# A change to a kernel

A Trainium2 kernel in raw Bass. Each change is traced through the code before it is run; then its result is given, and at the end why.

## The inputs

From the reference program:

~~~python
kernel_name = 'mk_gnn_preln_d2_gnn_r32_9a7814'
~~~

The reference program's inputs, by name, type and shape:

~~~text
x: float32 [50000, 128]
src: int32 [25000]
dst: int32 [25000]
edge_attr_128: float32 [25000, 128]
L0_gnn_W: float32 [128, 128]
L0_gnn_b: float32 [128]
L0_gnn_eps: float32 [1]
L1_gnn_u: float32 [16, 128]
L1_gnn_W1: float32 [128, 512]
L1_gnn_b1: float32 [128]
L1_gnn_W2: float32 [128, 384]
L1_gnn_b2: float32 [128]
~~~

## The kernel

This version passes the check below. Parts that the changes do not touch are left out, as marked.

~~~python
from contextlib import ExitStack
import concourse.bass as bass
from concourse import mybir
ALU = mybir.AluOpType
ACT = mybir.ActivationFunctionType
AX = mybir.AxisListType
F32 = mybir.dt.float32
I32 = mybir.dt.int32
P = 128
ROWS = 4
BATCH = P * ROWS
PAIR = 2 * P
UNROLL = 4
BAND_BELOW = 2
BAND_ABOVE = 2
LN_EPS = 1e-5
class Plan:
    def __init__(self, count, dense0=None, edge0=None):
        self.count, self.dense0, self.edge0 = count, dense0, edge0
        ends = [b + count for b in (dense0, edge0) if b is not None]
        self.steps = max(ends)
    def has_dense(self, s):
        return self.dense0 is not None and self.dense0 <= s < self.dense0 + self.count
# ... lines 24 to 34 left out
        self.plan, self.turn, self.slot, self.known = plan, turn, slot, known
    def at(self, offset):
        s = self.slot + offset
        return Step(self.plan, self.turn + s // UNROLL, s % UNROLL, self.known + offset)
# ... lines 39 to 59 left out
def count_before(step, start, per=1):
    return (step.number - start) * per
# ... lines 62 to 83 left out
def gnn_kernel(nc, x, src, dst, edge_attr, W0, b0, eps, u, W1, b1, W2, b2, out):
    N, D = x.shape
    E = src.shape[0]
    assert D == P
    n_batch = -(-N // BATCH)
    n_pair = -(-E // PAIR)
# ... lines 90 to 94 left out
    tail_edges = E - (n_pair - 1) * PAIR
    assert P < tail_edges < PAIR
    pad_edges = n_pair * PAIR - E
    DUMPS = 4
    assert n_pair % 2 == 0
    x1_dram = nc.dram_tensor("x1_scratch", (N + DUMPS * P, D), F32, kind="Internal").ap()
    agg_dram = nc.dram_tensor("agg_scratch", (N + DUMPS * P, D), F32, kind="Internal").ap()
    dst_dram = nc.dram_tensor("dst_padded", (n_pair * PAIR,), I32, kind="Internal").ap()
    src_dram = nc.dram_tensor("src_padded", (n_pair * PAIR,), I32, kind="Internal").ap()
    with ExitStack() as ctx:
        def sb(name, shape, dt=F32):
            return ctx.enter_context(nc.sbuf_tensor(name, shape, dt))
        def sem(name):
            return ctx.enter_context(nc.semaphore(name))
        ident = sb("ident", [P, P])
        later = sb("later", [P, PAIR])
        ones_row = sb("ones_row", [1, P])
        w0_node = sb("w0_node", [P, P])
        w0_edge = sb("w0_edge", [P, P])
        w1T = sb("w1T", [P, 4, P])
        w2T = sb("w2T", [P, 3, P])
        c1_row = sb("c1_row", [1, 2, P])
        c2_fill = sb("c2_fill", [P, ROWS, P])
        eps_ln = sb("eps_ln", [P, 1])
# ... lines 119 to 122 left out
        fast = sb("fast", [1, 1], I32)
        landed = sb("landed", [1, n_pair], I32)
        X = sb("X", [P, UNROLL, 8, P])
        H = sb("H", [P, 2, 8, P])
# ... lines 127 to 130 left out
        sd = sb("sd", [P, 2, 8])
# ... lines 132 to 138 left out
        node_out = sb("node_out", [P, 2, ROWS, P])
# ... lines 140 to 142 left out
        b0_row = agg_in[0:1, 0, :, :]
# ... lines 144 to 148 left out
        bank = [ctx.enter_context(nc.psum_tensor(f"bank{i}", [P, 4, P], F32)) for i in range(8)]
        w1_in, w2_in = hT, eT
        pair_i = [X[0:n_pair, 0, 0:2, :].bitcast(I32), X[0:n_pair, 0, 2:4, :].bitcast(I32)]
        pair_f = [X[0:n_pair, 1, 0:2, :], X[0:n_pair, 1, 2:4, :]]
        equal = eT[:, :, :].rearrange("p (q c) d -> p q (c d)", q=2)
        u_col = sb("u_col", [P, 1])
        u_wide = H[:, 0, 0, :]
        eps_col = sb("eps_col", [P, 1])
        brow = H[0:1, 1, 0:2, :]
        pad_dst = sb("pad_dst", [1, pad_edges], I32)
        pad_src = sb("pad_src", [1, pad_edges], I32)
        dump_i = sb("dump_i", [P, DUMPS], I32)
        dump_f = sb("dump_f", [P, DUMPS])
        base_i = sb("base_i", [P, 1], I32)
        base_f = sb("base_f", [P, 1])
        least_f = H[0:1, 1, 2, 0:n_pair]
        overlap = H[0:1, 1, 3, 0:n_pair]
        extreme = H[0:1, 1, 4:6, 0:n_pair]
        least_i = H[0:1, 1, 6, 0:n_pair].bitcast(I32)
        bound = sb("bound", [P, 4])
        ok = sb("ok", [P, 1])
        ones_col = sb("ones_col", [P, 1])
        zero_row = H[:, 0, 1, :]
        with ExitStack() as setup:
            def ssem(name):
                return ctx.enter_context(nc.semaphore(name))
            weights_in = ssem("weights_in")
            rows_in = ssem("rows_in")
            pads_ready = ssem("pads_ready")
            padded = ssem("padded")
            pairs_in = ssem("pairs_in")
            dump_zeroed = ssem("dump_zeroed")
            consts = ssem("consts")
            dve_consts = ssem("dve_consts")
            pairs_f = ssem("pairs_f")
            turned = ssem("turned")
            w_ready = ssem("w_ready")
            biased = ssem("biased")
            chain = ssem("chain")
            counted = ssem("counted")
            table_link = ssem("table_link")
            block = setup.enter_context(nc.Block())
            @block.sync
            def _(sp):
                sp.dma_start(w1_in[:, :, :], W1.rearrange("o (c k) -> o c k", c=4)).then_inc(weights_in, 16)
                sp.dma_start(w2_in[:, 0:3, :], W2.rearrange("o (c k) -> o c k", c=3)).then_inc(weights_in, 16)
                sp.dma_start(w0_edge[:, :], W0).then_inc(weights_in, 16)
                with nc.allow_non_contiguous_dma(reason="one vector, a number to a partition"):
                    sp.dma_start(u_col[:, :], u[0:1, :].rearrange("a d -> d a")).then_inc(weights_in, 16)
                sp.dma_start(eps_col[:, :], eps.rearrange("(a d) -> a d", a=1).partition_broadcast(P)).then_inc(weights_in, 16)
                for r in range(ROWS):
                    sp.dma_start(b0_row[:, r, :], b0.rearrange("(a d) -> a d", a=1)).then_inc(rows_in, 16)
                sp.dma_start(brow[:, 0, :], b1.rearrange("(a d) -> a d", a=1)).then_inc(rows_in, 16)
                sp.dma_start(brow[:, 1, :], b2.rearrange("(a d) -> a d", a=1)).then_inc(rows_in, 16)
                sp.dma_start(dst_dram[0:E], dst).then_inc(padded, 16)
                sp.dma_start(src_dram[0:E], src).then_inc(padded, 16)
                sp.wait_ge(pads_ready, 2)
                sp.dma_start(dst_dram[E:n_pair * PAIR], pad_dst[0:1, :]).then_inc(padded, 16)
                sp.dma_start(src_dram[E:n_pair * PAIR], pad_src[0:1, :]).then_inc(padded, 16)
                sp.wait_ge(padded, 64)
                for t, of in enumerate((src_dram, dst_dram)):
                    sp.dma_start(pair_i[t], of.rearrange("(q h e) -> q h e", h=2, e=P)).then_inc(pairs_in, 16)
                sp.wait_ge(dve_consts, 4)
                for h in range(DUMPS):
                    sp.dma_start(x1_dram[N + h * P:N + (h + 1) * P, :], zero_row).then_inc(dump_zeroed, 16)
                for h in range(DUMPS):
                    sp.dma_start(agg_dram[N + h * P:N + (h + 1) * P, :], zero_row).then_inc(dump_zeroed, 16)
                sp.wait_ge(dump_zeroed, 2 * DUMPS * 16)
            @block.gpsimd
            def _(pool):
                nc.gpsimd.iota(pad_dst[:, :], pattern=[[1, pad_edges]], base=N + DUMPS * P - pad_edges,
                               channel_multiplier=0).then_inc(pads_ready, 1)
                nc.gpsimd.memset(pad_src[:, :], 0).then_inc(pads_ready, 1)
                nc.gpsimd.iota(dump_i[:, :], pattern=[[P, DUMPS]], base=N, channel_multiplier=1).then_inc(consts, 1)
                nc.gpsimd.iota(base_i[:, :], pattern=[[0, 1]], base=0, channel_multiplier=BATCH).then_inc(consts, 1)
                nc.gpsimd.iota(least_i[:, 0::2], pattern=[[32, n_pair // 2]], base=-32, channel_multiplier=0)
                nc.gpsimd.iota(least_i[:, 1::2], pattern=[[32, n_pair // 2]], base=0,
                               channel_multiplier=0).then_inc(consts, 1)
                pool.wait_ge(dve_consts, 2)
                nc.gpsimd.affine_select(out=ident[:, :], in_=ident[:, :], compare_op=ALU.not_equal, fill=1.0,
                                        base=0, pattern=[[-1, P]], channel_multiplier=1).then_inc(consts, 1)
                nc.gpsimd.affine_select(out=later[:, :], in_=later[:, :], compare_op=ALU.is_gt, fill=0.0,
                                        base=0, pattern=[[1, PAIR]], channel_multiplier=-1).then_inc(consts, 1)
            @block.tensor
            def _(pe):
                pe.wait_ge(consts, 5)
                pe.wait_ge(weights_in, 80)
                for c in range(4):
                    nc.tensor.transpose(bank[0][:, c, :], w1_in[:, c, :], ident[:, :])
                for c in range(3):
                    last = nc.tensor.transpose(bank[1][:, c, :], w2_in[:, c, :], ident[:, :])
                last.then_inc(turned, 1)
                pe.wait_ge(pairs_f, 2)
                for t in range(2):
                    for h in range(2):
                        last = nc.tensor.transpose(bank[2][:, 2 * t + h, 0:n_pair], pair_f[t][:, h, :],
                                                   ident[0:n_pair, 0:n_pair])
                last.then_inc(turned, 1)
                pe.wait_ge(chain, 4)
                for m in range(2):
                    last = nc.tensor.transpose(bank[4][0:1, 1 + m, 0:n_pair], bound[0:n_pair, m:m + 1],
                                               ident[0:n_pair, 0:n_pair])
                last.then_inc(turned, 1)
                pe.wait_ge(w_ready, 3)
                pe.wait_ge(rows_in, 16 * (ROWS + 2))
                pe.wait_ge(dve_consts, 5)
                for c, wu in enumerate((w1T[:, 3, :], w2T[:, 2, :])):
                    nc.tensor.matmul(bank[3][:, c, :], u_wide, wu, start=True, stop=False)
                    last = nc.tensor.matmul(bank[3][:, c, :], ones_row[:, :], brow[:, c, :], start=False, stop=True)
                last.then_inc(biased, 1)
                pe.wait_ge(chain, 6)
                nc.tensor.matmul(bank[5][0:1, 0, 0:1], ok[0:n_pair, :], ones_col[0:n_pair, :],
                                 start=True, stop=True).then_inc(counted, 1)
            @block.vector
            def _(dve):
                nc.vector.memset(ident[:, :], 0.0).then_inc(dve_consts, 1)
                nc.vector.memset(later[:, :], 1.0).then_inc(dve_consts, 1)
                nc.vector.memset(ones_col[:, :], 1.0).then_inc(dve_consts, 1)
                nc.vector.memset(zero_row, 0.0).then_inc(dve_consts, 1)
                nc.vector.memset(ones_row[:, :], 1.0).then_inc(dve_consts, 1)
                nc.vector.memset(eps_ln[:, :], LN_EPS).then_inc(dve_consts, 1)
                dve.wait_ge(pairs_in, 32)
                for t in range(2):
                    nc.vector.tensor_copy(pair_f[t], pair_i[t]).then_inc(pairs_f, 1)
                dve.wait_ge(consts, 5)
                nc.vector.tensor_copy(dump_f[:, :], dump_i[:, :]).then_inc(chain, 1)
                nc.vector.tensor_copy(base_f[:, :], base_i[:, :]).then_inc(chain, 1)
                dve.wait_ge(pairs_f, 2)
                nc.vector.tensor_reduce(bound[0:n_pair, 0:1], pair_f[1], AX.XY, ALU.max).then_inc(chain, 1)
                nc.vector.tensor_reduce(bound[0:n_pair, 1:2], pair_f[1], AX.XY, ALU.min).then_inc(chain, 1)
                dve.wait_ge(chain, 4)
                nc.vector.tensor_scalar(bound[0:n_pair, 2:3], bound[0:n_pair, 0:1], base_f[0:n_pair, :],
                                        float((BAND_ABOVE + 1) * BATCH), ALU.subtract, ALU.is_lt).then_inc(chain, 1)
                dve.wait_ge(chain, 5)
                nc.vector.tensor_scalar(bound[0:n_pair, 3:4], bound[0:n_pair, 1:2], base_f[0:n_pair, :],
                                        float(-BAND_BELOW * BATCH), ALU.subtract, ALU.is_ge).then_inc(w_ready, 1)
                dve.wait_ge(w_ready, 1)
                nc.vector.tensor_tensor(ok[0:n_pair, :], bound[0:n_pair, 2:3], bound[0:n_pair, 3:4],
                                        ALU.mult).then_inc(chain, 1)
                dve.wait_ge(weights_in, 80)
                nc.vector.tensor_scalar(u_wide, zero_row, u_col[:, :], None, ALU.add).then_inc(w_ready, 1)
                nc.vector.tensor_scalar(eps_col[:, :], eps_col[:, :], 1.0, None, ALU.add).then_inc(chain, 1)
                dve.wait_ge(turned, 1)
                nc.vector.tensor_copy(w1T[:, :, :], bank[0][:, :, :])
                nc.vector.tensor_copy(w2T[:, :, :], bank[1][:, 0:3, :]).then_inc(w_ready, 1)
                dve.wait_ge(chain, 7)
                nc.vector.tensor_scalar(w0_node[:, :], w0_edge[:, :], eps_col[:, :], None, ALU.mult)
                dve.wait_ge(turned, 2)
                for t in range(2):
                    for h in range(2):
                        nc.vector.tensor_copy(index[:, :, 2 * t + h], bank[2][:, 2 * t + h, 0:n_pair])
                for h in range(2):
                    last = nc.vector.tensor_copy(dst_f[:, :, h], bank[2][:, 2 + h, 0:n_pair])
                last.then_inc(chain, 1)
                dve.wait_ge(chain, 8)
                for d in range(DUMPS):
                    of = (slice(None), slice(d // 2, None, 2), d % 2)
                    nc.vector.tensor_scalar(to_dump[of], dst_f[of], -1.0, dump_f[:, d:d + 1], ALU.mult, ALU.add)
                dve.wait_ge(turned, 3)
                nc.vector.tensor_copy(extreme, bank[4][0:1, 1:3, 0:n_pair]).then_inc(table_link, 1)
                nc.vector.tensor_copy(least_f, least_i).then_inc(table_link, 1)
                dve.wait_ge(table_link, 2)
                nc.vector.tensor_tensor(overlap[:, 1:], extreme[:, 1, 1:], extreme[:, 0, 0:n_pair - 1],
                                        ALU.is_le).then_inc(table_link, 1)
                dve.wait_ge(table_link, 3)
                nc.vector.scalar_tensor_tensor(out=landed[:, 1:], in0=overlap[:, 1:], scalar=32.0, in1=least_f[:, 1:],
                                               op0=ALU.mult, op1=ALU.add)
                dve.wait_ge(biased, 1)
                for r in range(2):
                    nc.vector.tensor_copy(c1_row[:, r, :], bank[3][0:1, 0, :])
                for r in range(ROWS):
                    nc.vector.tensor_copy(c2_fill[:, r, :], bank[3][:, 1, :])
                dve.wait_ge(counted, 1)
                nc.vector.tensor_scalar(fast[:, :], bank[5][0:1, 0, 0:1], float(n_pair) - 0.5, None,
                                        ALU.is_ge).then_inc(chain, 1)
                dve.wait_ge(chain, 9)
        def node_rows(table, step):
            if step.last_batch:
                rows = table[N - tail_nodes:N, :].rearrange("(p r) d -> p r d", r=tail_rows)
                return rows, tail_parts, tail_rows
            rows = table[bass.ds(step.batch * BATCH, BATCH), :].rearrange("(p r) d -> p r d", r=ROWS)
            return rows, P, ROWS
# ... lines 331 to 335 left out
        def layer_phase(name, second, fast_plan, slow_plan, fill=False):
            with ExitStack() as scope:
                def psem(what, of=None):
                    key = f"{of or layer}_{what}"
                    if key not in semaphores:
                        semaphores[key] = ctx.enter_context(nc.semaphore(key))
# ... lines 342 to 371 left out
                z_link = psem("z_link")
                node_out_ready = psem("node_out_ready")
# ... lines 374 to 378 left out
                def wait_scattered(eng, step, e0):
                    eng.wait_ge(scattered[(step.known - e0) % 2], uses_in_two(step, e0) * 32)
                def wait_all_scattered(eng):
                    for parity in range(2):
                        eng.wait_ge(scattered[parity], 32 * (n_pair // 2))
# ... lines 384 to 395 left out
                def _(sp):
                    def program(plan):
                        d0, e0 = plan.dense0, plan.edge0
                        def tick(now):
                            ahead = now.at(3)
                            if ahead.dense:
                                if now.at(-1).dense:
                                    sp.wait_ge(node_out_ready, count_before(now, d0))
                                rows, parts, r = node_rows(x1_dram if second else x, ahead)
                                sp.dma_start(X[0:parts, ahead.slot, 0:r, :], rows).then_inc(x_in[ahead.slot], 16)
                            ahead = now.at(2)
                            if ahead.edge and second:
                                if now.at(-2).edge:
                                    sp.wait_ge(edge_flipped, count_before(now.at(-1), e0))
                                if ahead.last_pair:
                                    first = (n_pair - 1) * PAIR
                                    sp.dma_start(attr[:, ahead.slot, 0, :], edge_attr[first:first + P, :])\
                                      .then_inc(side_in[ahead.slot], 16)
                                    sp.dma_start(attr[0:tail_edges - P, ahead.slot, 1, :],
                                                 edge_attr[first + P:E, :]).then_inc(side_in[ahead.slot], 16)
                                else:
                                    rows = edge_attr[bass.ds(ahead.pair * PAIR, PAIR), :]
                                    sp.dma_start(attr[:, ahead.slot, :, :], rows.rearrange("(h e) d -> e h d", h=2))\
                                      .then_inc(side_in[ahead.slot], 16)
                            if ahead.edge and not second:
                                if now.at(-2).edge:
                                    sp.wait_ge(same_ready, count_before(now.at(-1), e0))
                                row = dst_dram[bass.ds(ahead.pair * PAIR, PAIR)].rearrange("(a e) -> a e", a=1)
                                sp.dma_start(dst_row[:, ahead.slot, :], row.partition_broadcast(P))\
                                  .then_inc(side_in[ahead.slot], 16)
                            if now.dense and not second:
                                rows, parts, r = node_rows(agg_dram, now)
                                sp.dma_start(rows, c2_fill[0:parts, 0:r, :]).then_inc(filled, 16)
                            done = now.at(-1)
                            if done.dense:
                                sp.wait_ge(node_out_ready, count_before(now, d0))
                                rows, parts, r = node_rows(out if second else x1_dram, done)
                                sp.dma_start(rows, node_out[0:parts, done.slot % 2, 0:r, :])\
                                  .then_inc(stored[done.slot % 2], 16)
                            if now.dense and second:
                                if e0 is not None:
                                    last_pair = now.at(BAND_ABOVE - d0 + e0)
                                    if last_pair.edge:
                                        if last_pair.at(-1).edge:
                                            wait_scattered(sp, last_pair.at(-1), e0)
                                        wait_scattered(sp, last_pair, e0)
                                    else:
                                        wait_all_scattered(sp)
                                if now.at(-2).dense:
                                    sp.wait_ge(z_link, count_before(now.at(-1), d0))
                                rows, parts, r = node_rows(agg_dram, now)
                                sp.dma_start(agg_in[0:parts, now.slot % 2, 0:r, :], rows)\
                                  .then_inc(agg_loaded[now.slot % 2], 16)
                        run_steps(sp, plan, tick)
                        if d0 is not None:
                            for s in range(2):
                                sp.wait_ge(stored[s], 16 * len(range(s, n_batch, 2)))
                            if not second:
                                sp.wait_ge(filled, 16 * n_batch)
                    both_plans(sp, program)
                @block.gpsimd
                def _(pool):
                    def program(plan):
                        d0, e0 = plan.dense0, plan.edge0
                        if e0 is None:
                            return
                        def tick(now):
                            done = now.at(-3 if second else -2)
                            if done.edge:
                                pool.wait_ge(edge_out_ready, count_before(done.at(1), e0))
                                pool.wait_ge(placed, count_before(done.at(1), e0))
                                if done.at(-2).edge:
                                    wait_scattered(pool, done.at(-2), e0)
                                if done.at(-4).edge:
                                    pool.wait_ge(scattered[(done.known - e0 + 1) % 2],
                                                 pool.value_load(landed[0:1, bass.ds(done.pair, 1)],
                                                                 min_val=32, max_val=32 * n_pair))
                                elif done.at(-1).edge:
                                    wait_scattered(pool, done.at(-1), e0)
                                if d0 is not None and not second:
                                    reach = e0 - BAND_ABOVE
                                    whole = done.at(-reach)
                                    if whole.dense:
                                        pool.wait_ge(stored[whole.slot % 2], slot2_uses(whole, d0) * 16)
                                        pool.wait_ge(stored[1 - whole.slot % 2], slot2_uses(whole.at(-1), d0) * 16)
                                    else:
                                        for s in range(2):
                                            pool.wait_ge(stored[s], 16 * len(range(s, n_batch, 2)))
                                pool.sem_inc(pool_passed, 1)
                                for h in range(2):
                                    nc.gpsimd.indirect_dma_start(
                                        out=scatter_to[:, :],
                                        out_offset=bass.IndirectOffsetOnAxis(
                                            ap=scatter_at[:, done.slot, h:h + 1], axis=0),
                                        in_=edge_out[:, done.slot % 2, h, :], in_offset=None,
                                        compute_op=ALU.add).then_inc(scattered[(done.known - e0) % 2], 16)
                            ahead = now.at(3)
                            if ahead.edge:
                                pool.wait_ge(staged, count_before(ahead.at(1), e0))
                                if now.at(-1).edge:
                                    pool.wait_ge(h_ready, count_before(now, 0))
                                pool.sem_inc(pool_passed, 1)
                                for c in range(n_src):
                                    nc.gpsimd.indirect_dma_start(
                                        out=X[:, ahead.slot, 4 + c, :], out_offset=None,
                                        in_=gather_from[:, :],
                                        in_offset=bass.IndirectOffsetOnAxis(
                                            ap=gather_at[:, ahead.slot, c:c + 1], axis=0))\
                                        .then_inc(edge_in[ahead.slot], 16)
                        run_steps(pool, plan, tick)
                        wait_all_scattered(pool)
                    both_plans(pool, program)
# ... lines 508 to 624 left out
                def _(act):
                    def program(plan):
                        d0, e0 = plan.dense0, plan.edge0
                        def tick(now):
                            nxt, later_step = now.at(1), now.at(2)
                            w = now.slot % 2
                            def deviation():
                                lo, hi = normalised(later_step, second)
                                r = later_step.slot % 2
                                act.wait_ge(mv_ready, count_before(now.at(3), 0))
                                nc.scalar.activation(sd[:, r, lo:hi], spread[:, r, lo:hi], ACT.Sqrt,
                                                     bias=eps_ln[:, :], scale=1.0 / P).then_inc(sd_ready, 1)
                            def normalise(part, parts):
                                if not (nxt.dense or nxt.edge):
                                    return
                                lo, hi = normalised(nxt, second)
                                q = nxt.slot % 2
                                if part == 0:
                                    act.wait_ge(coef_ready, count_before(nxt.at(1), 0))
                                    if now.at(-1).dense:
                                        act.wait_ge(flipped, count_before(now, d0))
                                    if now.at(-1).edge:
                                        act.wait_ge(edge_flipped if second else summed, count_before(now, e0))
                                for t in range(lo + (hi - lo) * part // parts, lo + (hi - lo) * (part + 1) // parts):
                                    last = nc.scalar.activation(H[:, q, t, :], X[:, nxt.slot, t, :], ACT.Relu,
                                                                bias=nmr[:, q, t:t + 1], scale=rstd[:, q, t:t + 1])
                                if part == parts - 1:
                                    last.then_inc(h_ready, 1)
                            def copy_hT():
                                act.wait_ge(flipped, count_before(now.at(1), d0))
                                if now.at(-1).dense:
                                    act.wait_ge(node_made, count_before(now, d0))
                                nc.scalar.copy(hT[:, :, :], bank[w if not second else 5][:, :, :])\
                                    .then_inc(hT_ready, 1)
                            def copy_sumT(of):
                                act.wait_ge(summed, count_before(of.at(1), e0))
                                if of.at(-1).edge:
                                    act.wait_ge(projected, count_before(of, e0))
                                nc.scalar.copy(sumT[:, :, :], bank[3 if second else 2][:, 0:2, :])\
                                    .then_inc(sumT_ready, 1)
                            done = now.at(-1)
                            if not second:
                                normalise(0, 2)
                                if now.dense:
                                    copy_hT()
                                normalise(1, 2)
                                if later_step.dense or later_step.edge:
                                    deviation()
                                if now.edge:
                                    copy_sumT(now)
                                if done.edge:
                                    act.wait_ge(projected, count_before(now, e0))
                                    if now.at(-3).edge:
                                        wait_scattered(act, now.at(-2).at(-1), e0)
                                    nc.scalar.copy(edge_out[:, done.slot % 2, :, :], bank[3][:, 0:2, :])\
                                        .then_inc(edge_out_ready, 1)
                                if now.edge:
                                    act.wait_ge(same_ready, count_before(now.at(1), e0))
                                    nc.scalar.copy(same[:, bass.ds(now.pair, 1), :].rearrange("p a c -> p (a c)"),
                                                   equal[:, w, :]).then_inc(same_kept, 1)
                                return
                            normalise(0, 3)
                            if now.edge:
                                act.wait_ge(edge_flipped, count_before(now.at(1), e0))
                                if now.at(-1).edge:
                                    act.wait_ge(msg_made, count_before(now, e0))
                                nc.scalar.copy(eT[:, 0:4, :], bank[0][:, :, :])
                                nc.scalar.copy(eT[:, 4:6, :], bank[1][:, 0:2, :]).then_inc(eT_ready, 1)
                            if now.dense:
                                copy_hT()
# ... lines 695 to 700 left out
                            if now.edge:
                                act.wait_ge(msg_made, count_before(now.at(1), e0))
                                if now.at(-1).edge:
                                    act.wait_ge(summed, count_before(now, e0))
# ... lines 705 to 814 left out
_INS = ['x', 'src', 'dst', 'edge_attr_128', 'L0_gnn_W', 'L0_gnn_b', 'L0_gnn_eps', 'L1_gnn_u',
        'L1_gnn_W1', 'L1_gnn_b1', 'L1_gnn_W2', 'L1_gnn_b2']
def kernel(**inputs):
# ... lines 818 to 823 left out
    for name in _INS:
        a = _np.ascontiguousarray(inputs[name])
        arrays[f"in_{name}_dram"] = a
        args.append(nc.dram_tensor(f"in_{name}_dram", a.shape, _mybir.dt.from_np(a.dtype), kind="ExternalInput").ap())
    x = inputs['x']
    out = nc.dram_tensor("out_0_dram", x.shape, _mybir.dt.from_np(_np.dtype('float32')), kind="ExternalOutput").ap()
# ... lines 830 to 833 left out
~~~

## The check

Each version is built for the chip and then run in the instruction-level simulator with its race detector on. The run must end, and the outputs must be finite and agree with the reference within bounds. A version can fail by a data race, a semaphore race, a deadlock, NaN or inf, wrong values, a read of memory that it has not written, or a refusal by the build. The simulator fills memory that was never written with NaN and refuses most reads of bytes that still belong to an earlier tile.

## Change 1, to the kernel above

~~~diff
--- before.py
+++ after.py
@@ -99,8 +99,7 @@
     assert n_pair % 2 == 0
     x1_dram = nc.dram_tensor("x1_scratch", (N + DUMPS * P, D), F32, kind="Internal").ap()
     agg_dram = nc.dram_tensor("agg_scratch", (N + DUMPS * P, D), F32, kind="Internal").ap()
-    dst_dram = nc.dram_tensor("dst_padded", (n_pair * PAIR,), I32, kind="Internal").ap()
-    src_dram = nc.dram_tensor("src_padded", (n_pair * PAIR,), I32, kind="Internal").ap()
+    last_dst = nc.dram_tensor("last_dst", (PAIR,), I32, kind="Internal").ap()
     with ExitStack() as ctx:
         def sb(name, shape, dt=F32):
             return ctx.enter_context(nc.sbuf_tensor(name, shape, dt))
@@ -155,8 +154,6 @@
         u_wide = H[:, 0, 0, :]
         eps_col = sb("eps_col", [P, 1])
         brow = H[0:1, 1, 0:2, :]
-        pad_dst = sb("pad_dst", [1, pad_edges], I32)
-        pad_src = sb("pad_src", [1, pad_edges], I32)
         dump_i = sb("dump_i", [P, DUMPS], I32)
         dump_f = sb("dump_f", [P, DUMPS])
         base_i = sb("base_i", [P, 1], I32)
@@ -168,160 +165,176 @@
         bound = sb("bound", [P, 4])
         ok = sb("ok", [P, 1])
         ones_col = sb("ones_col", [P, 1])
-        zero_row = H[:, 0, 1, :]
+        zeros = H[:, 0, 1:1 + DUMPS, :]
+        last_quarter = (n_pair - 1) // 32 * 32
         with ExitStack() as setup:
             def ssem(name):
                 return ctx.enter_context(nc.semaphore(name))
             weights_in = ssem("weights_in")
             rows_in = ssem("rows_in")
             pads_ready = ssem("pads_ready")
-            padded = ssem("padded")
             pairs_in = ssem("pairs_in")
+            last_kept = ssem("last_kept")
             dump_zeroed = ssem("dump_zeroed")
-            consts = ssem("consts")
+            pool_consts = ssem("pool_consts")
             dve_consts = ssem("dve_consts")
             pairs_f = ssem("pairs_f")
-            turned = ssem("turned")
+            bounded = ssem("bounded")
+            band_link = ssem("band_link")
+            marked = ssem("marked")
+            index_turned = ssem("index_turned")
+            bounds_turned = ssem("bounds_turned")
+            w_turned = ssem("w_turned")
             w_ready = ssem("w_ready")
+            u_ready = ssem("u_ready")
+            one_eps = ssem("one_eps")
             biased = ssem("biased")
-            chain = ssem("chain")
             counted = ssem("counted")
+            dst_ready = ssem("dst_ready")
             table_link = ssem("table_link")
             block = setup.enter_context(nc.Block())
             @block.sync
             def _(sp):
+                sp.wait_ge(pads_ready, 2)
+                for t, of in enumerate((src, dst)):
+                    sp.dma_start(pair_i[t][0:n_pair - 1],
+                                 of[0:(n_pair - 1) * PAIR].rearrange("(q h e) -> q h e", h=2, e=P))\
+                      .then_inc(pairs_in, 16)
+                    sp.dma_start(pair_i[t][n_pair - 1:n_pair].rearrange("q h e -> q (h e)")[:, 0:tail_edges],
+                                 of[(n_pair - 1) * PAIR:E].rearrange("(a e) -> a e", a=1)).then_inc(pairs_in, 16)
+                sp.dma_start(w2_in[:, 0:3, :], W2.rearrange("o (c k) -> o c k", c=3)).then_inc(weights_in, 16)
                 sp.dma_start(w1_in[:, :, :], W1.rearrange("o (c k) -> o c k", c=4)).then_inc(weights_in, 16)
-                sp.dma_start(w2_in[:, 0:3, :], W2.rearrange("o (c k) -> o c k", c=3)).then_inc(weights_in, 16)
                 sp.dma_start(w0_edge[:, :], W0).then_inc(weights_in, 16)
                 with nc.allow_non_contiguous_dma(reason="one vector, a number to a partition"):
                     sp.dma_start(u_col[:, :], u[0:1, :].rearrange("a d -> d a")).then_inc(weights_in, 16)
                 sp.dma_start(eps_col[:, :], eps.rearrange("(a d) -> a d", a=1).partition_broadcast(P)).then_inc(weights_in, 16)
+                sp.dma_start(brow[:, 0, :], b1.rearrange("(a d) -> a d", a=1)).then_inc(rows_in, 16)
+                sp.dma_start(brow[:, 1, :], b2.rearrange("(a d) -> a d", a=1)).then_inc(rows_in, 16)
+                sp.wait_ge(dve_consts, 6)
+                for table in (x1_dram, agg_dram):
+                    sp.dma_start(table[N:N + DUMPS * P, :].rearrange("(p h) d -> p h d", h=DUMPS), zeros)\
+                      .then_inc(dump_zeroed, 16)
                 for r in range(ROWS):
                     sp.dma_start(b0_row[:, r, :], b0.rearrange("(a d) -> a d", a=1)).then_inc(rows_in, 16)
-                sp.dma_start(brow[:, 0, :], b1.rearrange("(a d) -> a d", a=1)).then_inc(rows_in, 16)
-                sp.dma_start(brow[:, 1, :], b2.rearrange("(a d) -> a d", a=1)).then_inc(rows_in, 16)
-                sp.dma_start(dst_dram[0:E], dst).then_inc(padded, 16)
-                sp.dma_start(src_dram[0:E], src).then_inc(padded, 16)
-                sp.wait_ge(pads_ready, 2)
-                sp.dma_start(dst_dram[E:n_pair * PAIR], pad_dst[0:1, :]).then_inc(padded, 16)
-                sp.dma_start(src_dram[E:n_pair * PAIR], pad_src[0:1, :]).then_inc(padded, 16)
-                sp.wait_ge(padded, 64)
-                for t, of in enumerate((src_dram, dst_dram)):
-                    sp.dma_start(pair_i[t], of.rearrange("(q h e) -> q h e", h=2, e=P)).then_inc(pairs_in, 16)
-                sp.wait_ge(dve_consts, 4)
-                for h in range(DUMPS):
-                    sp.dma_start(x1_dram[N + h * P:N + (h + 1) * P, :], zero_row).then_inc(dump_zeroed, 16)
-                for h in range(DUMPS):
-                    sp.dma_start(agg_dram[N + h * P:N + (h + 1) * P, :], zero_row).then_inc(dump_zeroed, 16)
-                sp.wait_ge(dump_zeroed, 2 * DUMPS * 16)
+                sp.wait_ge(pairs_in, 64)
+                sp.dma_start(last_dst.rearrange("(a e) -> a e", a=1),
+                             pair_i[1][n_pair - 1:n_pair].rearrange("q h e -> q (h e)")).then_inc(last_kept, 16)
+                sp.wait_ge(dump_zeroed, 32)
+                sp.wait_ge(rows_in, 16 * (ROWS + 2))
+                sp.wait_ge(last_kept, 16)
             @block.gpsimd
             def _(pool):
-                nc.gpsimd.iota(pad_dst[:, :], pattern=[[1, pad_edges]], base=N + DUMPS * P - pad_edges,
-                               channel_multiplier=0).then_inc(pads_ready, 1)
-                nc.gpsimd.memset(pad_src[:, :], 0).then_inc(pads_ready, 1)
-                nc.gpsimd.iota(dump_i[:, :], pattern=[[P, DUMPS]], base=N, channel_multiplier=1).then_inc(consts, 1)
-                nc.gpsimd.iota(base_i[:, :], pattern=[[0, 1]], base=0, channel_multiplier=BATCH).then_inc(consts, 1)
-                nc.gpsimd.iota(least_i[:, 0::2], pattern=[[32, n_pair // 2]], base=-32, channel_multiplier=0)
-                nc.gpsimd.iota(least_i[:, 1::2], pattern=[[32, n_pair // 2]], base=0,
-                               channel_multiplier=0).then_inc(consts, 1)
+                nc.gpsimd.memset(pair_i[0][last_quarter:n_pair, 1, tail_edges - P:], 0).then_inc(pads_ready, 1)
+                nc.gpsimd.iota(pair_i[1][last_quarter:n_pair, 1, tail_edges - P:], pattern=[[1, pad_edges]],
+                               base=N + DUMPS * P - pad_edges, channel_multiplier=0).then_inc(pads_ready, 1)
+                pool.wait_ge(pads_ready, 2)
                 pool.wait_ge(dve_consts, 2)
                 nc.gpsimd.affine_select(out=ident[:, :], in_=ident[:, :], compare_op=ALU.not_equal, fill=1.0,
-                                        base=0, pattern=[[-1, P]], channel_multiplier=1).then_inc(consts, 1)
+                                        base=0, pattern=[[-1, P]], channel_multiplier=1).then_inc(pool_consts, 1)
                 nc.gpsimd.affine_select(out=later[:, :], in_=later[:, :], compare_op=ALU.is_gt, fill=0.0,
-                                        base=0, pattern=[[1, PAIR]], channel_multiplier=-1).then_inc(consts, 1)
+                                        base=0, pattern=[[1, PAIR]], channel_multiplier=-1).then_inc(pool_consts, 1)
+                nc.gpsimd.iota(dump_i[:, :], pattern=[[P, DUMPS]], base=N, channel_multiplier=1).then_inc(pool_consts, 1)
+                nc.gpsimd.iota(base_i[:, :], pattern=[[0, 1]], base=0, channel_multiplier=BATCH).then_inc(pool_consts, 1)
+                nc.gpsimd.iota(least_i[:, 0::2], pattern=[[32, n_pair // 2]], base=-32,
+                               channel_multiplier=0).then_inc(pool_consts, 1)
+                nc.gpsimd.iota(least_i[:, 1::2], pattern=[[32, n_pair // 2]], base=0,
+                               channel_multiplier=0).then_inc(pool_consts, 1)
             @block.tensor
             def _(pe):
-                pe.wait_ge(consts, 5)
-                pe.wait_ge(weights_in, 80)
-                for c in range(4):
-                    nc.tensor.transpose(bank[0][:, c, :], w1_in[:, c, :], ident[:, :])
-                for c in range(3):
-                    last = nc.tensor.transpose(bank[1][:, c, :], w2_in[:, c, :], ident[:, :])
-                last.then_inc(turned, 1)
+                pe.wait_ge(pool_consts, 1)
                 pe.wait_ge(pairs_f, 2)
                 for t in range(2):
                     for h in range(2):
                         last = nc.tensor.transpose(bank[2][:, 2 * t + h, 0:n_pair], pair_f[t][:, h, :],
                                                    ident[0:n_pair, 0:n_pair])
-                last.then_inc(turned, 1)
-                pe.wait_ge(chain, 4)
+                last.then_inc(index_turned, 1)
+                pe.wait_ge(bounded, 2)
                 for m in range(2):
                     last = nc.tensor.transpose(bank[4][0:1, 1 + m, 0:n_pair], bound[0:n_pair, m:m + 1],
                                                ident[0:n_pair, 0:n_pair])
-                last.then_inc(turned, 1)
-                pe.wait_ge(w_ready, 3)
-                pe.wait_ge(rows_in, 16 * (ROWS + 2))
-                pe.wait_ge(dve_consts, 5)
+                last.then_inc(bounds_turned, 1)
+                pe.wait_ge(marked, 1)
+                nc.tensor.matmul(bank[5][0:1, 0, 0:1], ok[0:n_pair, :], ones_col[0:n_pair, :],
+                                 start=True, stop=True).then_inc(counted, 1)
+                pe.wait_ge(weights_in, 80)
+                for c in range(3):
+                    nc.tensor.transpose(bank[1][:, c, :], w2_in[:, c, :], ident[:, :])
+                for c in range(4):
+                    last = nc.tensor.transpose(bank[0][:, c, :], w1_in[:, c, :], ident[:, :])
+                last.then_inc(w_turned, 1)
+                pe.wait_ge(w_ready, 1)
+                pe.wait_ge(u_ready, 1)
+                pe.wait_ge(rows_in, 32)
+                pe.wait_ge(dve_consts, 4)
                 for c, wu in enumerate((w1T[:, 3, :], w2T[:, 2, :])):
                     nc.tensor.matmul(bank[3][:, c, :], u_wide, wu, start=True, stop=False)
                     last = nc.tensor.matmul(bank[3][:, c, :], ones_row[:, :], brow[:, c, :], start=False, stop=True)
                 last.then_inc(biased, 1)
-                pe.wait_ge(chain, 6)
-                nc.tensor.matmul(bank[5][0:1, 0, 0:1], ok[0:n_pair, :], ones_col[0:n_pair, :],
-                                 start=True, stop=True).then_inc(counted, 1)
+            @block.scalar
+            def _(act):
+                act.wait_ge(dve_consts, 5)
+                nc.scalar.activation(sd[:, 0, 0:1], eps_ln[:, :], ACT.Sqrt)
+                act.wait_ge(w_turned, 1)
+                nc.scalar.copy(w2T[:, :, :], bank[1][:, 0:3, :])
+                nc.scalar.copy(w1T[:, :, :], bank[0][:, :, :]).then_inc(w_ready, 1)
+                act.wait_ge(biased, 1)
+                for r in range(ROWS):
+                    nc.scalar.copy(c2_fill[:, r, :], bank[3][:, 1, :])
+                for r in range(2):
+                    nc.scalar.copy(c1_row[:, r, :], bank[3][0:1, 0, :])
             @block.vector
             def _(dve):
                 nc.vector.memset(ident[:, :], 0.0).then_inc(dve_consts, 1)
                 nc.vector.memset(later[:, :], 1.0).then_inc(dve_consts, 1)
                 nc.vector.memset(ones_col[:, :], 1.0).then_inc(dve_consts, 1)
-                nc.vector.memset(zero_row, 0.0).then_inc(dve_consts, 1)
                 nc.vector.memset(ones_row[:, :], 1.0).then_inc(dve_consts, 1)
                 nc.vector.memset(eps_ln[:, :], LN_EPS).then_inc(dve_consts, 1)
-                dve.wait_ge(pairs_in, 32)
+                nc.vector.memset(zeros, 0.0).then_inc(dve_consts, 1)
+                dve.wait_ge(pairs_in, 64)
                 for t in range(2):
                     nc.vector.tensor_copy(pair_f[t], pair_i[t]).then_inc(pairs_f, 1)
-                dve.wait_ge(consts, 5)
-                nc.vector.tensor_copy(dump_f[:, :], dump_i[:, :]).then_inc(chain, 1)
-                nc.vector.tensor_copy(base_f[:, :], base_i[:, :]).then_inc(chain, 1)
                 dve.wait_ge(pairs_f, 2)
-                nc.vector.tensor_reduce(bound[0:n_pair, 0:1], pair_f[1], AX.XY, ALU.max).then_inc(chain, 1)
-                nc.vector.tensor_reduce(bound[0:n_pair, 1:2], pair_f[1], AX.XY, ALU.min).then_inc(chain, 1)
-                dve.wait_ge(chain, 4)
-                nc.vector.tensor_scalar(bound[0:n_pair, 2:3], bound[0:n_pair, 0:1], base_f[0:n_pair, :],
-                                        float((BAND_ABOVE + 1) * BATCH), ALU.subtract, ALU.is_lt).then_inc(chain, 1)
-                dve.wait_ge(chain, 5)
-                nc.vector.tensor_scalar(bound[0:n_pair, 3:4], bound[0:n_pair, 1:2], base_f[0:n_pair, :],
-                                        float(-BAND_BELOW * BATCH), ALU.subtract, ALU.is_ge).then_inc(w_ready, 1)
-                dve.wait_ge(w_ready, 1)
-                nc.vector.tensor_tensor(ok[0:n_pair, :], bound[0:n_pair, 2:3], bound[0:n_pair, 3:4],
-                                        ALU.mult).then_inc(chain, 1)
-                dve.wait_ge(weights_in, 80)
-                nc.vector.tensor_scalar(u_wide, zero_row, u_col[:, :], None, ALU.add).then_inc(w_ready, 1)
-                nc.vector.tensor_scalar(eps_col[:, :], eps_col[:, :], 1.0, None, ALU.add).then_inc(chain, 1)
-                dve.wait_ge(turned, 1)
-                nc.vector.tensor_copy(w1T[:, :, :], bank[0][:, :, :])
-                nc.vector.tensor_copy(w2T[:, :, :], bank[1][:, 0:3, :]).then_inc(w_ready, 1)
-                dve.wait_ge(chain, 7)
-                nc.vector.tensor_scalar(w0_node[:, :], w0_edge[:, :], eps_col[:, :], None, ALU.mult)
-                dve.wait_ge(turned, 2)
+                nc.vector.tensor_reduce(bound[0:n_pair, 0:1], pair_f[1], AX.XY, ALU.max).then_inc(bounded, 1)
+                nc.vector.tensor_reduce(bound[0:n_pair, 1:2], pair_f[1], AX.XY, ALU.min).then_inc(bounded, 1)
+                dve.wait_ge(index_turned, 1)
                 for t in range(2):
                     for h in range(2):
                         nc.vector.tensor_copy(index[:, :, 2 * t + h], bank[2][:, 2 * t + h, 0:n_pair])
                 for h in range(2):
                     last = nc.vector.tensor_copy(dst_f[:, :, h], bank[2][:, 2 + h, 0:n_pair])
-                last.then_inc(chain, 1)
-                dve.wait_ge(chain, 8)
+                last.then_inc(dst_ready, 1)
+                dve.wait_ge(pool_consts, 6)
+                nc.vector.tensor_copy(base_f[:, :], base_i[:, :]).then_inc(band_link, 1)
+                nc.vector.tensor_copy(dump_f[:, :], dump_i[:, :]).then_inc(table_link, 1)
+                nc.vector.tensor_copy(least_f, least_i).then_inc(table_link, 1)
+                dve.wait_ge(bounded, 2)
+                dve.wait_ge(band_link, 1)
+                nc.vector.tensor_scalar(bound[0:n_pair, 2:3], bound[0:n_pair, 0:1], base_f[0:n_pair, :],
+                                        float((BAND_ABOVE + 1) * BATCH), ALU.subtract, ALU.is_lt).then_inc(band_link, 1)
+                nc.vector.tensor_scalar(bound[0:n_pair, 3:4], bound[0:n_pair, 1:2], base_f[0:n_pair, :],
+                                        float(-BAND_BELOW * BATCH), ALU.subtract, ALU.is_ge).then_inc(band_link, 1)
+                dve.wait_ge(bounds_turned, 1)
+                nc.vector.tensor_copy(extreme, bank[4][0:1, 1:3, 0:n_pair]).then_inc(table_link, 1)
+                dve.wait_ge(band_link, 3)
+                nc.vector.tensor_tensor(ok[0:n_pair, :], bound[0:n_pair, 2:3], bound[0:n_pair, 3:4],
+                                        ALU.mult).then_inc(marked, 1)
+                dve.wait_ge(dst_ready, 1)
+                dve.wait_ge(table_link, 3)
                 for d in range(DUMPS):
                     of = (slice(None), slice(d // 2, None, 2), d % 2)
                     nc.vector.tensor_scalar(to_dump[of], dst_f[of], -1.0, dump_f[:, d:d + 1], ALU.mult, ALU.add)
-                dve.wait_ge(turned, 3)
-                nc.vector.tensor_copy(extreme, bank[4][0:1, 1:3, 0:n_pair]).then_inc(table_link, 1)
-                nc.vector.tensor_copy(least_f, least_i).then_inc(table_link, 1)
-                dve.wait_ge(table_link, 2)
                 nc.vector.tensor_tensor(overlap[:, 1:], extreme[:, 1, 1:], extreme[:, 0, 0:n_pair - 1],
                                         ALU.is_le).then_inc(table_link, 1)
-                dve.wait_ge(table_link, 3)
+                dve.wait_ge(table_link, 4)
                 nc.vector.scalar_tensor_tensor(out=landed[:, 1:], in0=overlap[:, 1:], scalar=32.0, in1=least_f[:, 1:],
                                                op0=ALU.mult, op1=ALU.add)
-                dve.wait_ge(biased, 1)
-                for r in range(2):
-                    nc.vector.tensor_copy(c1_row[:, r, :], bank[3][0:1, 0, :])
-                for r in range(ROWS):
-                    nc.vector.tensor_copy(c2_fill[:, r, :], bank[3][:, 1, :])
                 dve.wait_ge(counted, 1)
-                nc.vector.tensor_scalar(fast[:, :], bank[5][0:1, 0, 0:1], float(n_pair) - 0.5, None,
-                                        ALU.is_ge).then_inc(chain, 1)
-                dve.wait_ge(chain, 9)
+                nc.vector.tensor_scalar(fast[:, :], bank[5][0:1, 0, 0:1], float(n_pair) - 0.5, None, ALU.is_ge)
+                dve.wait_ge(weights_in, 80)
+                nc.vector.tensor_scalar(eps_col[:, :], eps_col[:, :], 1.0, None, ALU.add).then_inc(one_eps, 1)
+                nc.vector.tensor_scalar(u_wide, zeros[:, 0, :], u_col[:, :], None, ALU.add).then_inc(u_ready, 1)
+                dve.wait_ge(one_eps, 1)
+                nc.vector.tensor_scalar(w0_node[:, :], w0_edge[:, :], eps_col[:, :], None, ALU.mult)
         def node_rows(table, step):
             if step.last_batch:
                 rows = table[N - tail_nodes:N, :].rearrange("(p r) d -> p r d", r=tail_rows)
@@ -420,19 +433,16 @@
                             if ahead.edge and not second:
                                 if now.at(-2).edge:
                                     sp.wait_ge(same_ready, count_before(now.at(-1), e0))
-                                row = dst_dram[bass.ds(ahead.pair * PAIR, PAIR)].rearrange("(a e) -> a e", a=1)
+                                of = last_dst[:] if ahead.last_pair else dst[bass.ds(ahead.pair * PAIR, PAIR)]
+                                row = of.rearrange("(a e) -> a e", a=1)
                                 sp.dma_start(dst_row[:, ahead.slot, :], row.partition_broadcast(P))\
                                   .then_inc(side_in[ahead.slot], 16)
                             if now.dense and not second:
                                 rows, parts, r = node_rows(agg_dram, now)
                                 sp.dma_start(rows, c2_fill[0:parts, 0:r, :]).then_inc(filled, 16)
-                            done = now.at(-1)
-                            if done.dense:
-                                sp.wait_ge(node_out_ready, count_before(now, d0))
-                                rows, parts, r = node_rows(out if second else x1_dram, done)
-                                sp.dma_start(rows, node_out[0:parts, done.slot % 2, 0:r, :])\
-                                  .then_inc(stored[done.slot % 2], 16)
                             if now.dense and second:
+                                if now.at(-2).dense:
+                                    sp.wait_ge(z_link, count_before(now.at(-1), d0))
                                 if e0 is not None:
                                     last_pair = now.at(BAND_ABOVE - d0 + e0)
                                     if last_pair.edge:
@@ -441,11 +451,15 @@
                                         wait_scattered(sp, last_pair, e0)
                                     else:
                                         wait_all_scattered(sp)
-                                if now.at(-2).dense:
-                                    sp.wait_ge(z_link, count_before(now.at(-1), d0))
                                 rows, parts, r = node_rows(agg_dram, now)
                                 sp.dma_start(agg_in[0:parts, now.slot % 2, 0:r, :], rows)\
                                   .then_inc(agg_loaded[now.slot % 2], 16)
+                            done = now.at(-1)
+                            if done.dense:
+                                sp.wait_ge(node_out_ready, count_before(now, d0))
+                                rows, parts, r = node_rows(out if second else x1_dram, done)
+                                sp.dma_start(rows, node_out[0:parts, done.slot % 2, 0:r, :])\
+                                  .then_inc(stored[done.slot % 2], 16)
                         run_steps(sp, plan, tick)
                         if d0 is not None:
                             for s in range(2):
@@ -667,17 +681,17 @@
                                 normalise(0, 2)
                                 if now.dense:
                                     copy_hT()
-                                normalise(1, 2)
-                                if later_step.dense or later_step.edge:
-                                    deviation()
-                                if now.edge:
-                                    copy_sumT(now)
                                 if done.edge:
                                     act.wait_ge(projected, count_before(now, e0))
                                     if now.at(-3).edge:
                                         wait_scattered(act, now.at(-2).at(-1), e0)
                                     nc.scalar.copy(edge_out[:, done.slot % 2, :, :], bank[3][:, 0:2, :])\
                                         .then_inc(edge_out_ready, 1)
+                                normalise(1, 2)
+                                if later_step.dense or later_step.edge:
+                                    deviation()
+                                if now.edge:
+                                    copy_sumT(now)
                                 if now.edge:
                                     act.wait_ge(same_ready, count_before(now.at(1), e0))
                                     nc.scalar.copy(same[:, bass.ds(now.pair, 1), :].rearrange("p a c -> p (a c)"),
~~~

### Trace

1. The hunks, in order.
- DRAM: `dst_dram` and `src_dram` go, `last_dst` (PAIR,) comes.
- SBUF: `pad_dst` and `pad_src` go.
- `zero_row` becomes `zeros` = `H[:, 0, 1:5, :]`, and `last_quarter` is new.
- Setup semaphores: `chain`, `turned`, `consts` and `padded` are split into `bounded`, `band_link`, `marked`, `index_turned`, `bounds_turned`, `w_turned`, `u_ready`, `one_eps`, `dst_ready`, `pool_consts` and `last_kept`.
- Sync: pairs are loaded straight from `src`/`dst`; the two `brow` loads come before the four `b0_row` loads; the final waits change.
- Pool: pads are written into `pair_i`, then ident, later and the iotas.
- PE: reordered; it waits `rows_in` 32 instead of 96.
- ACT: a new setup program writes `sd`, w1T, w2T, c1_row and c2_fill.
- DVE: reordered.
- Layer: `dst_row` source, SP store moved after the agg load, ACT `edge_out` copy moved earlier.

2. Pads. Pool writes `pair_i[0][last_quarter:n_pair, 1, tail_edges - P:]` and the same region of `pair_i[1]`, and each increments `pads_ready`. SP waits 2 before any pair DMA. The start partition is a multiple of 32. The DMAs then overwrite rows up to n_pair-2 and columns 0..tail_edges-1 of the last row, leaving exactly pad_edges = 256 - tail_edges padded words. The iota ends at N + 4*128 - 1, as before. Four DMAs add 64 to `pairs_in`, and both readers (DVE and SP) wait 64, the total. Every byte of the views is written before the copy.

3. `last_dst` is written from the last row after `pairs_in` 64, and `last_kept` 16 is waited before SP leaves setup. Its first reader is the layer-1 broadcast, so the read is of written DRAM. Could X slot 0 be overwritten while that DMA reads it? Only in a later phase, after this wait.

4. `zeros` and `dump_zeroed`. The memset of `zeros` is the sixth DVE increment; SP waits `dve_consts` 6. Two DMAs give 32, which is waited. The table view is 512 rows as 128 x 4, matching [128, 4, 128]. `u_wide` is H index 0, disjoint from 1..4. brow, least and extreme are in H half 1, also disjoint.

5. Pool constants. Increments run 1 ident, 2 later, 3 dump_i, 4 base_i, 5 and 6 least_i. PE waits 1 for ident; DVE waits 6. All come from Pool instructions. Could a later one fill PE's 1 before ident is complete? The Trainium skill's GPSIMD page lets cores run ahead, but each completion needs all eight cores, and each core handles instructions in turn, so the first increment is ident's.

6. DVE links. `bounded` reaches 2 with max and min. `band_link` goes 1 (base_f), then 2 and 3 with bound columns 2 and 3; the first comparison waits 1 and `ok` waits 3. `table_link` goes 1 dump_f, 2 least_f, 3 extreme, 4 overlap; to_dump and overlap wait 3, and landed waits 4. `dst_ready` covers dst_f. eps_col is covered by `one_eps` before w0_node. zeros, read by the u_wide instruction, was followed long before by waits on later DVE completions (`pairs_f` 2). These all agree.

7. ACT and PE in setup. ACT waits `dve_consts` 5, which is eps_ln in the new order (ident, later, ones_col, ones_row, eps_ln, zeros). PE wants ones_row, position 4, and waits 4; for ones_col it waited `marked`, later on DVE. Banks 0 and 1 are read by ACT after `w_turned`; bank 3 after `biased`. DVE reads bank 2 after `index_turned`, bank 4 after `bounds_turned`, bank 5 after `counted`. No bank is touched by two engines at once. The PE reads of w1T and w2T follow `w_ready` 1, the second of two ACT copies in FIFO order.

8. `rows_in`. The writers on SP are, in issue order:
`sp.dma_start(brow[:, 0, :], b1...).then_inc(rows_in, 16)`, `sp.dma_start(brow[:, 1, :], b2...).then_inc(rows_in, 16)`, then `sp.wait_ge(dve_consts, 6)`, the two zero stores, and four `b0_row` loads, each also `.then_inc(rows_in, 16)`. The total is 96. The old PE wait was `16 * (ROWS + 2)` = 96, the total. The new one is `pe.wait_ge(rows_in, 32)`.
Does 32 mean that both brow rows landed? Only if no b0_row increment can come first. Between the brow and b0_row issues SP waits solely for `dve_consts` 6, a DVE memset count, which says nothing about brow. So all six DMAs may be in flight. Two completed b0_row loads also give 32. On HWDGE a small DMA on k < 16 engines even posts 16 - k at once, so partial counts from several DMAs add up. The DMA page of the Trainium skill states that completion is not FIFO per issuing engine, and that a wait on a semaphore shared by DMAs in flight can pass early.

9. Does any other wait order brow before the PE matmul `ones_row[:, :], brow[:, c, :]`? PE's waits are `pool_consts`, `pairs_f`, `bounded`, `marked`, `weights_in` 80, `w_ready`, `u_ready`, `rows_in` and `dve_consts`. `weights_in` 80 covers DMAs issued before brow; SP's own `rows_in` 96 wait is in SP's stream, and PE does not follow it. Nothing else covers brow. The wait at 32 can be met by different increments, and the brow read is unordered with its write.

10. Ends of setup. w0_node and ACT's copies to c2_fill and c1_row have no trailing increment. Whether the Block's exit drains engines is not in the printed lines, so this stays undecided.

11. Layer moves. For `second`, SP now waits `z_link` and scatters before storing `done`. node_out for `now` needs the store of now-2, issued one tick earlier, so no printed cycle arises. In layer 1 ACT waits `projected` count_before(now) earlier; copy_sumT(now) already waited for the same value. PE's order is in the left-out `tick`, so whether projection of `done` needs this tick's second half of normalise cannot be seen; PE needs H of `now` there, made one tick earlier, as far as printed.

12. Weighing. The pads, constants and DVE chains close by their counts. The one open fault is `pe.wait_ge(rows_in, 32)` out of 96 from six DMAs that can be in flight together. It is met during setup, before any layer step, and it depends on no values. The expected report is a semaphore race on `rows_in`, with the data race on brow as its consequence.

Verdict before the run: it fails with a semaphore race (chance of passing: 14 in 100).

### Result

The version failed with a semaphore race.

~~~text
SemaphoreRace: PE (I-114) waits for semaphore $101 rows_in >= 32, which can be met by SP (I-62) (incremented it to 16), SP (I-63) (incremented it to 32) and also by SP (I-69) (incremented it to 80), SP (I-70) (incremented it to 96): on hardware the wait may pass after either.
~~~

## Trying a fix

Step 8 found it: PE I-114 is `pe.wait_ge(rows_in, 32)`; SP I-62 and I-63 are the `brow` loads, SP I-69 and I-70 the last two `b0_row` loads. Lowering the wait from 96 set it off; the `brow` loads need their own semaphore.

~~~diff
--- before.py
+++ after.py
@@ -173,4 +173,5 @@
             weights_in = ssem("weights_in")
             rows_in = ssem("rows_in")
+            brow_in = ssem("brow_in")
             pads_ready = ssem("pads_ready")
             pairs_in = ssem("pairs_in")
@@ -209,6 +210,6 @@
                     sp.dma_start(u_col[:, :], u[0:1, :].rearrange("a d -> d a")).then_inc(weights_in, 16)
                 sp.dma_start(eps_col[:, :], eps.rearrange("(a d) -> a d", a=1).partition_broadcast(P)).then_inc(weights_in, 16)
-                sp.dma_start(brow[:, 0, :], b1.rearrange("(a d) -> a d", a=1)).then_inc(rows_in, 16)
-                sp.dma_start(brow[:, 1, :], b2.rearrange("(a d) -> a d", a=1)).then_inc(rows_in, 16)
+                sp.dma_start(brow[:, 0, :], b1.rearrange("(a d) -> a d", a=1)).then_inc(brow_in, 16)
+                sp.dma_start(brow[:, 1, :], b2.rearrange("(a d) -> a d", a=1)).then_inc(brow_in, 16)
                 sp.wait_ge(dve_consts, 6)
                 for table in (x1_dram, agg_dram):
@@ -221,5 +222,5 @@
                              pair_i[1][n_pair - 1:n_pair].rearrange("q h e -> q (h e)")).then_inc(last_kept, 16)
                 sp.wait_ge(dump_zeroed, 32)
-                sp.wait_ge(rows_in, 16 * (ROWS + 2))
+                sp.wait_ge(rows_in, 16 * ROWS)
                 sp.wait_ge(last_kept, 16)
             @block.gpsimd
@@ -265,5 +266,5 @@
                 pe.wait_ge(w_ready, 1)
                 pe.wait_ge(u_ready, 1)
-                pe.wait_ge(rows_in, 32)
+                pe.wait_ge(brow_in, 32)
                 pe.wait_ge(dve_consts, 4)
                 for c, wu in enumerate((w1T[:, 3, :], w2T[:, 2, :])):
~~~

Both waits now ask for the whole total of their semaphore: `brow_in` 32 from two loads, `rows_in` 64 from four. No other increment can stand in, and PE's bias matmuls follow both `brow` writes. One more setup semaphore is a small risk. The larger one is a hidden fault: the ends of DVE's and ACT's setup streams and the moved layer steps rest partly on left-out lines. A pass is the likelier outcome. Chance of passing: 77 in 100.

The patched version passed the check.

The pass confirms the cause, in the simulator; the patched version was not run on a chip. The patch cures the fault and gives up nothing of the change: the `brow` loads stay early, and PE still does not wait for the `b0_row` loads. SP no longer waits for `brow` itself, but PE's wait for 32 covers both rows within setup. The other hunks passed together, none tested alone.

## Why change 1 failed

An increment that a wait did not count is harmless if it is ordered after the wait or after the increments that the wait counted. Those of the `b0_row` loads were ordered after neither: SP's one wait between the two groups, `sp.wait_ge(dve_consts, 6)`, concerns memsets. The Trainium skill's DMA page gives the reason, since completion is not FIFO per issuing engine. Before the change, the wait for the full total protected the shared semaphore. On a chip PE could read `brow` before it is written and spoil the bias rows (not run).

The trace in hindsight. The forecast was right. Steps 8 and 9 decided it and hold. Step 10 rested on the unseen exit of the Block, and step 11 on the left-out PE `tick`; the failing run stops at the semaphore and settles neither, but the patched version keeps both places unchanged and passed the check, which settles them for the simulator only.

To carry over. When a wait on a DMA semaphore asks for only a part of the total, check that each increment left out is ordered after the wait or after the increments that the wait counts; if one is ordered after neither, order it or give it a semaphore of its own.
